# A change to a kernel

A Trainium2 kernel in raw Bass. Each change is traced through the code before it is run; then its result is given, and at the end why.

## The kernel

This version passes the check below. Parts that the changes do not touch are left out, as marked.

~~~python
import math
from contextlib import ExitStack
import concourse.bass as bass
from concourse import mybir
P = 128
F32 = mybir.dt.float32
I32 = mybir.dt.int32
U32 = mybir.dt.uint32
ALU = mybir.AluOpType
ACT = mybir.ActivationFunctionType
AX = mybir.AxisListType
EPS = 1e-5
GT = 4
GS = 4
LC = 7
AHEAD = 4
XF = 3
XP = 5
XR = 9
XW = 3
XY = 6
SCATTER_AT = 11
ADD_AT = 8
CONSTS = 17
FIRST_LIST = 4
LIST_STEP = 4
FINISH_GAP = 3.45
TILE_GAP = 1.75
def plan(NB, NG, NJ, NE):
    done_at = []
    for n in range(NB - 1):
        g = int((NG * GT * P * math.sqrt((NB - 1 - n) / NB) - 1024) // (GT * P))
        done_at.append(NG - 1 - max(g, 0))
    done_at.append(NG - 1)
    finish = []
    for n in range(NB - 1):
        finish.append(max(done_at[n] + 1, AHEAD + math.ceil(FINISH_GAP * n), finish[-1] + 3 if finish else 0))
    finish.append(NG)
    lists = []
    for n in [*range(FIRST_LIST, NB - 2, LIST_STEP), NB - 2]:
        lists.append((n, 2 * (n + 1) - (NE - 1)))
    lists.append((NB - 1, NJ))
    begin, list_of = [], []
    at = 0.0
    for c, (n, upto) in enumerate(lists):
        ready = finish[n] + SCATTER_AT + 2
        for j in range(len(begin), upto):
            at = max(at + (TILE_GAP if at < NG else 1.0), ready)
            begin.append(math.ceil(at))
            list_of.append(c)
    return done_at, finish, lists, begin, list_of
def build(nc, x, src, dst, w_self, w_neigh, b_gnn, gamma, beta, w_r, b_r, w1, b1, w2, b2, out):
    NP, D = x.shape
    NB = NP // P
    NT = src.shape[1]
    NG = NT // GT
    DK = D // P
    NE, _, H = w1.shape
    HK = H // P
    R = D + 2
    NJ = (2 * NP + NE * (P - 1)) // P
    CAP = NP + P
    LC_N = NB // LC
    assert NB % LC == 0 and NG % GS == 0 and NJ <= P and DK == 2 and NE == 8
    done_at, finish, lists, begin, list_of = plan(NB, NG, NJ, NE)
    END = begin[-1] + ADD_AT + 1
    table = nc.dram_tensor("feature_table", [NP, D], F32, kind="Internal").ap()
    rows_tab = nc.dram_tensor("expert_rows", [NE * CAP + P, R], F32, kind="Internal").ap()
    def load_values(engine, row, most, **check):
        return nc.values_load_multi_w_load_instructions(row, engines=[engine], min_val=0, max_val=most, **check)[1]
    unchecked = {"skip_runtime_bounds_check_because": "worked out on the chip from node numbers, within these bounds"}
    with ExitStack() as ctx:
        def sb(name, shape, dt=F32):
            return ctx.enter_context(nc.sbuf_tensor(name, shape, dt))
        def sem(name):
            return ctx.enter_context(nc.semaphore(name))
        bank = [ctx.enter_context(nc.psum_tensor(f"bank{i}", [P, 512], F32)) for i in range(8)]
        turned_b, hidden_b, result_b, sums_b, product_b, small_b = bank[2:8]
        heap = sb("heap", [P, NB * D])
        xs = heap[:, :].rearrange("p (b d) -> p b d", b=NB)
        w2_sb = heap[:, 0:HK * NE * D].rearrange("p (k e d) -> p k e d", k=HK, e=NE)
        behind = HK * NE * D
        w1_of = [heap[:, behind + s * DK * H:behind + (s + 1) * DK * H].rearrange("p (k h) -> p k h", k=DK) for s in range(XW)]
        behind += XW * DK * H
        hid = [heap[:, behind + s * H:behind + (s + 1) * H].rearrange("p (k t) -> p k t", k=HK) for s in range(2)]
# ... lines 86 to 97 left out
        b1_sb = sb("b1_sb", [P, NE, HK])
        b2_sb = sb("b2_sb", [P, NE, D])
# ... lines 100 to 107 left out
        half = sb("half", [P, 2])
        signs = sb("signs", [P, 2])
# ... lines 110 to 130 left out
        xf = [sb(f"xf{s}", [P, D]) for s in range(XF)]
# ... lines 132 to 135 left out
        normal_t = [sb(f"normal_t{s}", [P, DK, P]) for s in range(2)]
# ... lines 137 to 144 left out
        choice = [sb(f"choice{s}", [P, 2, NE]) for s in range(2)]
        both = [sb(f"both{s}", [P, NE]) for s in range(2)]
        lead = [sb(f"lead{s}", [P, 1]) for s in range(2)]
        share = [sb(f"share{s}", [P, 1]) for s in range(2)]
# ... lines 149 to 153 left out
        full_i = sb("full_i", [1, NE], I32)
        fresh = sb("fresh", [1, NE])
        upto = sb("upto", [1, NE + 1])
        handed = sb("handed", [1, NE])
        tile_0 = sb("tile_0", [1, NE + 1])
        tile_d = sb("tile_d", [1, NE])
        reach = sb("reach", [1, NJ, NE])
        list_f = sb("list_f", [1, 2, NJ])
        list_i = sb("list_i", [1, NJ, 2], I32)
        end_i = sb("end_i", [1, NE], I32)
        row = [sb(f"row{s}", [P, R]) for s in range(XR)]
        row_t = [sb(f"row_t{s}", [P, DK, P]) for s in range(2)]
        y_out = [sb(f"y_out{s}", [P, D]) for s in range(XY)]
        small_in, dst_in, src_in, w2_in, b_in = (sem(n) for n in ("small_in", "dst_in", "src_in", "w2_in", "b_in"))
        x_in = [sem(f"x_in{c}") for c in range(LC_N)]
        consts, agg_zero, ring_ones = (sem(n) for n in ("consts", "agg_zero", "ring_ones"))
        var_ready, root_ready, stats_ready, feat_ready = (sem(n) for n in ("var_ready", "root_ready", "stats_ready", "feat_ready"))
# ... lines 171 to 183 left out
                def one(n):
                    return sem(f"{name}_{n}")
                def ring_of(n, depth):
                    return [sem(f"{name}_{n}{s}") for s in range(depth if planned else 1)]
# ... lines 188 to 228 left out
            def slot(self, n, depth):
                return n % depth if self.planned else 0
            def use(self, n, depth):
                return n // depth + 1 if self.planned else n + 1
            def freed(self, n, depth):
                return max(n - depth + 1, 0) if self.planned else n
        main, again = Pass("p", True), Pass("r", False)
        block = ctx.enter_context(nc.Block())
        def nodes(t, b):
            return t[bass.ds(b * P, P), :]
        def in_slot(t):
            return [j for j in range(NJ) if begin[j] == t]
        def stage_in(t, k):
            return [n for n in range(NB) if finish[n] + k == t]
        list_at = {n: c for c, (n, upto_n) in enumerate(lists)}
        @block.sync
        def _(sp):
            def hold(s, v):
                if isinstance(v, int) and v == 0:
                    return
                sp.wait_ge(s, v)
                if not isinstance(v, int):
                    sp.sem_inc(gate_sp, 1)
# ... lines 252 to 272 left out
            def load_nodes(S, n, b):
                s = S.slot(n, XF)
                hold(S.normal, S.freed(n, XF))
                hold(S.x1_out[s], 16 * (S.use(n, XF) - 1))
                sp.dma_start(xf[s][:, :], nodes(x, b)).then_inc(S.node_in[s], 16)
                sp.dma_start(ff[s][:, :], nodes(table, b)).then_inc(S.node_in[s], 16)
            def store_x1(S, n, b):
                s = S.slot(n, XF)
                hold(S.x1_set, n + 1)
                sp.dma_start(nodes(out, b), xf[s][:, :]).then_inc(S.x1_out[s], 16)
            def all_placed(S, n):
                if S.planned:
                    for m in range(max(n - XP + 1, 0), n + 1):
                        sp.wait_ge(S.scattered[m % XP], 32 * (m // XP + 1))
                else:
                    sp.wait_ge(S.scattered[0], 32 * (n + 1))
            def close_lists(S, n_lists):
                sp.wait_ge(S.listed, n_lists)
                for e0 in range(0, NE, 4):
                    ends = load_values(mybir.EngineType.SP, end_i[0:1, e0:e0 + 4], NE * CAP - P, **unchecked)
                    for end in ends:
                        sp.dma_start(rows_tab[bass.ds(end, P), :], empty_row[:, :]).then_inc(S.ends_out, 16)
                sp.wait_ge(S.ends_out, 16 * NE)
            def load_tile(S, j):
                s, w = S.slot(j, XR), S.slot(j, XW)
                hold(S.y_added, 16 * S.freed(j, XR))
                hold(S.hidden, S.freed(j, XW))
                e, = load_values(mybir.EngineType.SP, list_i[0:1, bass.ds(j, 1), 0], NE - 1, **unchecked)
                at, = load_values(mybir.EngineType.SP, list_i[0:1, bass.ds(j, 1), 1], NE * CAP, **unchecked)
                sp.dma_start(row[s][:, :], rows_tab[bass.ds(at, P), :]).then_inc(S.row_in[s], 16)
                for k in range(DK):
                    sp.dma_start(w1_of[w][:, k, :], w1[bass.ds(e, 1), k * P:(k + 1) * P, :].rearrange("o p h -> p (o h)")).then_inc(S.w1_in[w], 16)
            load_nodes(main, 0, NB - 1)
            for k in range(HK):
                sp.dma_start(w2_sb[:, k, :, :], w2[:, k * P:(k + 1) * P, :].rearrange("e p d -> p e d")).then_inc(w2_in, 16)
            sp.dma_start(b1_sb[:, :, :], b1).then_inc(b_in, 16)
            sp.dma_start(b2_sb[:, :, :], b2.broadcast_to([P, NE * D]).rearrange("p (e d) -> p e d", e=NE)).then_inc(b_in, 16)
            seen = -1
            for t in range(END):
                for n in stage_in(t, 2):
                    store_x1(main, n, NB - 1 - n)
                for n in stage_in(t, -2):
                    if n:
                        load_nodes(main, n, NB - 1 - n)
                for j in in_slot(t + 2):
                    c = list_of[j]
                    if c > seen:
                        all_placed(main, lists[c][0])
                        if c == len(lists) - 1:
                            close_lists(main, c + 1)
                        sp.wait_ge(main.listed, c + 1)
                        seen = c
                    load_tile(main, j)
            sp.wait_ge(trash_out, 32)
            n_miss = sp.value_load(missed_i[0:1, 0:1], min_val=0, max_val=2 * NT * P)
            with sp.If(n_miss > 0):
                sp.wait_ge(edges_done, 1)
                load_nodes(again, 0, 0)
                store_x1(again, 0, 0)
                with sp.Fori(1, NB) as n:
                    load_nodes(again, n, n)
                    store_x1(again, n, n)
                all_placed(again, NB - 1)
                close_lists(again, 1)
                load_tile(again, 0)
                with sp.Fori(1, NJ) as j:
                    load_tile(again, j)
        @block.gpsimd
        def _(pool):
            def hold(s, v):
                if isinstance(v, int) and v == 0:
                    return
                pool.wait_ge(s, v)
                if not isinstance(v, int):
                    pool.sem_inc(gate_pool, 1)
# ... lines 348 to 353 left out
            pool.iota(rows_128[:, :], [[P, P]], base=0, channel_multiplier=0, **precise).then_inc(consts, 1)
            pool.memset(half[:, :], 0.5).then_inc(consts, 1)
            pool.memset(signs[:, 0:1], 0.5).then_inc(consts, 1)
            pool.memset(signs[:, 1:2], -0.5).then_inc(consts, 1)
            pool.memset(eps_2[:, :], EPS * EPS).then_inc(consts, 1)
# ... lines 359 to 370 left out
            def gather(t):
                g, q = NG - 1 - t, t % GS
                if t >= GS:
                    pool.wait_ge(summed, t - GS + 1)
                for i in range(GT):
                    k = g * GT + i
                    pool.indirect_dma_start(ring[:, q * GT + i, 0:D], None, table,
                                            bass.IndirectOffsetOnAxis(src_sb[:, k:k + 1], 0)).then_inc(gathered[q], 16)
            def scatter_rows(S, n):
                s = S.slot(n, XP)
                hold(S.second, n + 1)
                hold(S.rows_set, n + 1)
                for c in range(2):
                    pool.indirect_dma_start(rows_tab, bass.IndirectOffsetOnAxis(slot_i[s][:, c:c + 1], 0),
                                            rows[s][:, c, :], None).then_inc(S.scattered[s], 16)
            def x1_stored(S, n):
                if S.planned:
                    for m in range(max(n - XF + 1, 0), n + 1):
                        pool.wait_ge(S.x1_out[m % XF], 16 * (m // XF + 1))
                else:
                    pool.wait_ge(S.x1_out[0], 16 * (n + 1))
            def add_rows(S, j):
                hold(S.y_added, 16 * j)
                hold(S.y_set, j + 1)
                pool.indirect_dma_start(out, bass.IndirectOffsetOnAxis(row[S.slot(j, XR)][:, D + 1:R].bitcast(I32), 0),
                                        y_out[S.slot(j, XY)][:, :], None, compute_op=ALU.add).then_inc(S.y_added, 16)
            pool.wait_ge(src_in, 16)
            pool.wait_ge(table_out, 16 * LC_N)
            pool.wait_ge(ring_ones, 1)
            seen = -1
            for t in range(END):
                if t < NG:
                    gather(t)
                for n in stage_in(t, SCATTER_AT):
                    scatter_rows(main, n)
                for j in in_slot(t - ADD_AT):
                    if list_of[j] > seen:
                        seen = list_of[j]
                        x1_stored(main, lists[seen][0])
                        pool.wait_ge(trash_out, 32)
                    add_rows(main, j)
            pool.wait_ge(main.y_added, 16 * NJ)
            n_miss = pool.value_load(missed_i[0:1, 0:1], min_val=0, max_val=2 * NT * P)
            with pool.If(n_miss > 0):
# ... lines 415 to 420 left out
                                            bass.IndirectOffsetOnAxis(idx[:, 0:1], 0)).then_inc(m_gathered, 16)
                scatter_rows(again, 0)
                with pool.Fori(1, NB) as n:
                    scatter_rows(again, n)
                x1_stored(again, NB - 1)
                add_rows(again, 0)
                with pool.Fori(1, NJ) as j:
                    add_rows(again, j)
                pool.wait_ge(again.y_added, 16 * NJ)
        @block.scalar
        def _(act):
            def hold(s, v):
                if isinstance(v, int) and v == 0:
                    return
                act.wait_ge(s, v)
                if not isinstance(v, int):
                    act.sem_inc(gate_act, 1)
            for c in range(LC_N):
                lo, hi = c * LC, (c + 1) * LC
                act.wait_ge(var_ready, c + 1)
                act.activation(rstd[:, lo:hi], rstd[:, lo:hi], ACT.Sqrt).then_inc(root_ready, 1)
                act.wait_ge(stats_ready, c + 1)
                for b in range(lo, hi):
                    act.activation(xs[:, b, :], xs[:, b, :], ACT.Identity, bias=nmr[:, b:b + 1],
                                   scale=rstd[:, b:b + 1]).then_inc(feat_ready, 1)
            act.wait_ge(consts, CONSTS)
            act.wait_ge(small_in, 16 * 7)
            def copy_sums(S, n):
                hold(S.produced, S.freed(n, 2))
                hold(S.sums_turned, n + 1)
                act.copy(sums_t[S.slot(n, 2)][:, :, :], sums_b[:, :].rearrange("p (k t) -> p k t", k=2 * DK)).then_inc(S.sums_copied, 1)
            def root(S, n):
                s = S.slot(n, 2)
                hold(S.moments, n + 1)
                act.activation(nscale[s][:, :], nmv[s][:, 1:2], ACT.Sqrt, bias=eps_2[:, 0:1], scale=1.0 + EPS).then_inc(S.root, 1)
            def second_row(S, n):
                s = S.slot(n, XP)
                hold(S.normal, n + 1)
                act.copy(rows[s][:, 1, 0:D], rows[s][:, 0, 0:D]).then_inc(S.second, 1)
            def copy_normal(S, n):
                hold(S.routed, S.freed(n, 2))
                hold(S.normal_turned, n + 1)
                for k in range(DK):
                    last = act.activation(normal_t[S.slot(n, 2)][:, k, :], small_b[:, k * P:(k + 1) * P], ACT.Identity,
                                          bias=gb_sb[:, 1, k:k + 1], scale=gb_sb[:, 0, k:k + 1])
                last.then_inc(S.normal_copied, 1)
            def shares(S, n):
                s = S.slot(n, 2)
                hold(S.lead_set, n + 1)
                act.activation(share[s][:, :], lead[s][:, :], ACT.Tanh, scale=0.5).then_inc(S.shared, 1)
            def copy_row(S, j):
                s = S.slot(j, 2)
                hold(S.hidden, S.freed(j, 2))
                hold(S.row_turned, j + 1)
                for k in range(DK):
                    last = act.activation(row_t[s][:, k, :], turned_b[:, k * P:(k + 1) * P], ACT.Identity,
                                          bias=gb_sb[:, 1, k:k + 1], scale=gb_sb[:, 0, k:k + 1])
                last.then_inc(S.row_copied, 1)
            def gelu(S, j):
                s = S.slot(j, 2)
                hold(S.biased, j + 1)
                act.activation(hid[s], hid[s], ACT.Gelu).then_inc(S.gelu, 1)
            for t in range(END):
                for j in in_slot(t):
                    copy_row(main, j)
                for j in in_slot(t - 1):
                    gelu(main, j)
                for n in stage_in(t, 3):
                    copy_normal(main, n)
                for n in stage_in(t, 4):
                    shares(main, n)
                for n in stage_in(t, 1):
                    root(main, n)
                for n in stage_in(t, 2):
                    second_row(main, n)
                for n in stage_in(t, 0):
                    copy_sums(main, n)
            n_miss = act.value_load(missed_i[0:1, 0:1], min_val=0, max_val=2 * NT * P)
            with act.If(n_miss > 0):
                act.wait_ge(edges_done, 1)
                def finish_again(n):
                    copy_sums(again, n)
                    root(again, n)
                    second_row(again, n)
                    copy_normal(again, n)
                    shares(again, n)
                def tile_again(j):
                    copy_row(again, j)
                    gelu(again, j)
                finish_again(0)
                with act.Fori(1, NB) as n:
                    finish_again(n)
                tile_again(0)
                with act.Fori(1, NJ) as j:
                    tile_again(j)
        @block.tensor
        def _(pe):
            def hold(s, v):
                if isinstance(v, int) and v == 0:
                    return
                pe.wait_ge(s, v)
                if not isinstance(v, int):
                    pe.sem_inc(gate_pe, 1)
            pe.sem_inc(m_sum, 1)
            pe.wait_ge(consts, CONSTS)
            pe.wait_ge(base_ready, 1)
            pe.matmul(product_b[:, 0:NG], ones[0:1, :], base_f, start=True, stop=True).then_inc(base_bc, 1)
            pe.wait_ge(miss_sum, 1)
            pe.matmul(small_b[0:1, 0:1], n_missed[:, 0:1], ones[:, 0:1], start=True, stop=True).then_inc(miss_bc, 1)
            pe.wait_ge(small_in, 16 * 7)
            pe.wait_ge(ring_ones, 1)
            def turn(to, rows_of):
                for k in range(DK):
                    last = pe.transpose(to[:, k * P:(k + 1) * P], rows_of[:, k * P:(k + 1) * P], ident[:, :])
                return last
# ... lines 536 to 556 left out
            def product(S, n):
                t = sums_t[S.slot(n, 2)]
                hold(S.sums_copied, n + 1)
                hold(S.x1_set, S.freed(n, 1))
                for k in range(DK):
                    pe.matmul(product_b[:, D:2 * D], t[:, k, :], wn_sb[:, k, :], start=(k == 0), stop=(k == DK - 1))
                for k in range(DK):
                    pe.matmul(product_b[:, 0:D], t[:, DK + k, :], ws_sb[:, k, :], start=(k == 0), stop=False)
                pe.matmul(product_b[:, 0:D], ones[0:1, :], bg_sb[:, :], start=False, stop=True).then_inc(S.produced, 1)
            def turn_normal(S, n):
                hold(S.normal, n + 1)
                hold(S.acc_set, S.freed(n, 1))
                if S.planned and n - 1 in list_at:
                    pe.wait_ge(S.c_list, 12 * list_at[n - 1] + 1)
                turn(small_b, rows[S.slot(n, XP)][:, 0, :]).then_inc(S.normal_turned, 1)
            def router(S, n):
                hold(S.normal_copied, n + 1)
                for k in range(DK):
                    last = pe.matmul(small_b[:, D:D + NE], normal_t[S.slot(n, 2)][:, k, :], wr_sb[:, k, :],
                                     start=(k == 0), stop=(k == DK - 1))
                last.then_inc(S.routed, 1)
            def place(S, n):
                hold(S.chosen, n + 1)
                pe.matmul(small_b[:, D + 16:D + 16 + NE], upper[:, :], both[S.slot(n, 2)][:, :], start=True, stop=False)
                pe.matmul(small_b[:, D + 16:D + 16 + NE], ones[:, :], placed_so_far[:, :], start=False, stop=True).then_inc(S.placed, 1)
            def count(S, c, n):
                pe.wait_ge(S.acc_set, n + 1)
                if c:
                    pe.wait_ge(S.listed, c)
                pe.matmul(small_b[0:1, D + 32:D + 32 + NE], ones[:, 0:1], placed_so_far[:, :], start=True, stop=True).then_inc(S.counted, 1)
            def turn_row(S, j):
                hold(S.row_in[S.slot(j, XR)], 16 * S.use(j, XR))
                hold(S.row_copied, S.freed(j, 1))
                turn(turned_b, row[S.slot(j, XR)]).then_inc(S.row_turned, 1)
            def hidden(S, j):
                w = S.slot(j, XW)
                hold(S.row_copied, j + 1)
                hold(S.w1_in[w], 16 * DK * S.use(j, XW))
                hold(S.biased, S.freed(j, 1))
                for c in range(HK):
                    for k in range(DK):
                        last = pe.matmul(hidden_b[:, c * P:(c + 1) * P], w1_of[w][:, k, c * P:(c + 1) * P],
                                         row_t[S.slot(j, 2)][:, k, :], start=(k == 0), stop=(k == DK - 1))
                last.then_inc(S.hidden, 1)
            def results(S, j):
                s = S.slot(j, 2)
                hold(S.gelu, j + 1)
                hold(S.c_y, S.freed(j, 1))
                e, = load_values(mybir.EngineType.PE, list_i[0:1, bass.ds(j, 1), 0], NE - 1, **unchecked)
                for k in range(HK):
                    last = pe.matmul(result_b[:, 0:D], hid[s][:, k, :],
                                     w2_sb[:, k, bass.ds(e, 1), :].rearrange("p o d -> p (o d)"), start=(k == 0), stop=(k == HK - 1))
                last.then_inc(S.result, 1)
            for t in range(END):
                for j in in_slot(t):
                    turn_row(main, j)
                for j in in_slot(t - 1):
                    hidden(main, j)
                for n in stage_in(t, 6):
                    if n in list_at:
                        count(main, list_at[n], n)
                for n in stage_in(t, 5):
                    place(main, n)
                for n in stage_in(t, 4):
                    router(main, n)
                for n in stage_in(t, 3):
                    turn_normal(main, n)
                for n in stage_in(t, 1):
                    product(main, n)
                for j in in_slot(t - 2):
                    if j == 0:
                        pe.wait_ge(w2_in, 16 * HK)
                    results(main, j)
                for n in stage_in(t, 0):
# ... lines 631 to 635 left out
            with pe.If(n_miss > 0):
                with pe.Fori(0, NT) as t:
                    pe.wait_ge(m_gathered, 16 * (t + 1))
                    pe.sem_inc(gate_pe, 1)
                    with pe.Fori(0, NB) as w:
                        pe.wait_ge(m_hot, NB * t + w + 1)
                        pe.wait_ge(m_add, NB * t + w + 1)
                        pe.matmul(bank[0][:, 0:D + 1], onehot[:, 0, 0, :], ring[:, 0, :],
                                  start=True, stop=True).then_inc(m_sum, 1)
                pe.wait_ge(edges_done, 1)
                def finish_again(n):
                    turn_sums(again, n, n)
                    product(again, n)
                    turn_normal(again, n)
                    router(again, n)
                    place(again, n)
                def tile_again(j):
                    turn_row(again, j)
                    hidden(again, j)
                    results(again, j)
                finish_again(0)
                with pe.Fori(1, NB) as n:
                    finish_again(n)
                count(again, 0, NB - 1)
                pe.wait_ge(again.listed, 1)
                tile_again(0)
                with pe.Fori(1, NJ) as j:
                    tile_again(j)
        @block.vector
        def _(dve):
            def hold(s, v):
                if isinstance(v, int) and v == 0:
                    return
                dve.wait_ge(s, v)
                if not isinstance(v, int):
                    dve.sem_inc(gate_dve, 1)
            links = [0]
            def link(ins):
                links[0] += 1
                ins.then_inc(chain, 1)
                dve.wait_ge(chain, links[0])
            def linker(s, first, count):
                done = [0]
                def after(ins):
                    done[0] += 1
                    assert done[0] <= count
                    ins.then_inc(s, 1)
                    hold(s, first + done[0])
                return after
# ... lines 685 to 739 left out
            def one_hots(t):
                g, q = NG - 1 - t, t % GS
                if t >= GS:
                    dve.wait_ge(summed, t - GS + 1)
                dve.tensor_tensor(onehot[:, q, :, :], iota[:, :].unsqueeze(1).broadcast_to([P, GT, P]),
                                  target[:, g * GT:(g + 1) * GT].unsqueeze(2).broadcast_to([P, GT, P]),
                                  ALU.is_equal).then_inc(hot_ready, 1)
# ... lines 747 to 756 left out
            def degrees(S, n, b):
                s = S.slot(n, 2)
                after = linker(S.c_degree, 2 * n, 2)
                if S.planned:
                    dve.wait_ge(added, min(finish[n] + 1, NG))
                else:
                    dve.tensor_copy(sums_again, agg[:, bass.ds(b, 1), 0:D].rearrange("p o d -> p (o d)")).then_inc(S.sums_set, 1)
                after(dve.tensor_scalar(ninv[s][:, :], agg[:, bass.ds(b, 1), D], 1.0, None, ALU.max))
                after(dve.reciprocal(ninv[s][:, :], ninv[s][:, :]))
            def x1_sums(S, n):
                s, s2 = S.slot(n, XF), S.slot(n, 2)
                after = linker(S.c_sum, 2 * n, 2)
                hold(S.produced, n + 1)
                after(dve.scalar_tensor_tensor(out=xf[s][:, :], in0=product_b[:, D:2 * D], scalar=ninv[s2][:, 0:1], in1=xf[s][:, :],
                                               op0=ALU.mult, op1=ALU.add))
                dve.tensor_tensor(xf[s][:, :], xf[s][:, :], product_b[:, 0:D], ALU.add).then_inc(S.x1_set, 1)
                hold(S.x1_set, n + 1)
                after(dve.bn_stats(nstats[s2][:, :], xf[s][:, :]))
                dve.bn_aggr(nmv[s2][:, :], nstats[s2][:, :]).then_inc(S.moments, 1)
            def normal(S, n):
                s, s2, p = S.slot(n, XF), S.slot(n, 2), S.slot(n, XP)
                after = linker(S.c_scale, n, 1)
                hold(S.root, n + 1)
                after(dve.reciprocal(nscale[s2][:, :], nscale[s2][:, :]))
                hold(S.scattered[p], 32 * (S.use(n, XP) - 1))
                dve.tensor_scalar(rows[p][:, 0, 0:D], xf[s][:, :], nmv[s2][:, 0:1], nscale[s2][:, 0:1],
                                  ALU.subtract, ALU.mult).then_inc(S.normal, 1)
            def choose(S, n):
                s = S.slot(n, 2)
                after = linker(S.c_choose, 5 * n, 5)
                hold(S.routed, n + 1)
                after(dve.tensor_tensor(logits[s][:, :], small_b[:, D:D + NE], br_sb[:, :], ALU.add))
                after(dve.max(top[s][:, :], logits[s][:, :]))
                dve.tensor_tensor(lead[s][:, :], top[s][:, 0:1], top[s][:, 1:2], ALU.subtract).then_inc(S.lead_set, 1)
                after(dve.max_index(top_i[s][:, :], top[s][:, :], logits[s][:, :]))
                after(dve.tensor_copy(top_f[s][:, :], top_i[s][:, 0:2]))
                after(dve.tensor_tensor(choice[s][:, :, :], iota[:, 0:NE].unsqueeze(1).broadcast_to([P, 2, NE]),
                                        top_f[s][:, :].unsqueeze(2).broadcast_to([P, 2, NE]), ALU.is_equal))
                dve.tensor_tensor(both[s][:, :], choice[s][:, 0, :], choice[s][:, 1, :], ALU.add).then_inc(S.chosen, 1)
            def slots(S, n, b):
                s, s2 = S.slot(n, XP), S.slot(n, 2)
                after = linker(S.c_place, 3 * n, 3)
                hold(S.placed, n + 1)
                after(dve.tensor_tensor(places[:, :], small_b[:, D + 16:D + 16 + NE], caps[:, 0:NE], ALU.add))
                after(dve.tensor_tensor(chosen_place[:, :, :], choice[s2][:, :, :],
                                        places[:, :].unsqueeze(1).broadcast_to([P, 2, NE]), ALU.mult))
                dve.tensor_tensor(placed_so_far[:, :], placed_so_far[:, :], both[s2][:, :], ALU.add).then_inc(S.acc_set, 1)
                after(dve.tensor_reduce(slot_f[:, :], chosen_place[:, :, :], AX.X, ALU.add))
                dve.tensor_copy(slot_i[s][:, :], slot_f[:, :])
                dve.tensor_copy(rows[s][:, :, D + 1].bitcast(I32), node_i[:, bass.ds(b, 1)].broadcast_to([P, 2]))
                hold(S.shared, n + 1)
                dve.scalar_tensor_tensor(out=rows[s][:, :, D], in0=signs[:, :], scalar=share[s2][:, 0:1], in1=half[:, :],
                                         op0=ALU.mult, op1=ALU.add).then_inc(S.rows_set, 1)
            def hand_out(S, c, first, upto_n, whole):
                k = upto_n - first
                after = linker(S.c_list, 12 * c, 12)
                dve.wait_ge(S.counted, c + 1)
                counts = small_b[0:1, D + 32:D + 32 + NE]
                if whole:
                    dve.tensor_tensor(end_i[:, :], counts, caps[0:1, 0:NE], ALU.add)
                    after(dve.tensor_scalar(full_i[:, :], counts, float(P - 1), None, ALU.add))
                else:
                    after(dve.tensor_copy(full_i[:, :], counts))
                after(dve.tensor_scalar(full_i[:, :], full_i[:, :], 7, None, ALU.arith_shift_right))
                after(dve.tensor_tensor(fresh[:, :], full_i[:, :], handed[:, :], ALU.subtract))
                after(dve.tensor_tensor_scan(upto[:, 1:], ones[0:1, 0:NE], fresh[:, :], 0.0, ALU.mult, ALU.add))
                after(dve.tensor_scalar(upto[:, 1:], upto[:, 1:], float(k), None, ALU.min))
                after(dve.tensor_tensor(fresh[:, :], handed[:, :], upto[:, 0:NE], ALU.subtract))
                dve.tensor_tensor(handed[:, :], fresh[:, :], upto[:, 1:], ALU.add)
                dve.tensor_copy(tile_0[:, NE:], caps[0:1, NE:])
                after(dve.scalar_tensor_tensor(out=tile_0[:, 0:NE], in0=fresh[:, :], scalar=float(P), in1=caps[0:1, 0:NE],
                                               op0=ALU.mult, op1=ALU.add))
                dve.tensor_tensor(tile_d[:, :], tile_0[:, 1:], tile_0[:, 0:NE], ALU.subtract)
                after(dve.tensor_tensor(reach[:, 0:k, :], iota[0:1, 0:k].unsqueeze(2).broadcast_to([1, k, NE]),
                                        upto[:, 1:].unsqueeze(1).broadcast_to([1, k, NE]), ALU.is_ge))
                after(dve.tensor_reduce(list_f[:, 0, 0:k], reach[:, 0:k, :], AX.X, ALU.add))
                dve.tensor_scalar(list_i[:, first:upto_n, 0], list_f[:, 0, 0:k], float(NE - 1), None, ALU.min)
                after(dve.tensor_tensor(reach[:, 0:k, :], reach[:, 0:k, :], tile_d[:, :].unsqueeze(1).broadcast_to([1, k, NE]), ALU.mult))
                after(dve.tensor_reduce(list_f[:, 1, 0:k], reach[:, 0:k, :], AX.X, ALU.add))
                after(dve.scalar_tensor_tensor(out=list_f[:, 1, 0:k], in0=rows_128[:, 0:k], scalar=tile_0[:, 0:1], in1=list_f[:, 1, 0:k],
                                               op0=ALU.add, op1=ALU.add))
                dve.tensor_scalar(list_i[:, first:upto_n, 1], list_f[:, 1, 0:k], float(NE * CAP), None, ALU.min).then_inc(S.listed, 1)
            def expert(j):
                return load_values(mybir.EngineType.DVE, list_i[0:1, bass.ds(j, 1), 0], NE - 1, **unchecked)[0]
            def hidden_bias(S, j, e):
                hold(S.result, S.freed(j, 2))
                hold(S.hidden, j + 1)
                dve.tensor_tensor(hid[S.slot(j, 2)], hidden_b[:, :].rearrange("p (k t) -> p k t", k=HK),
                                  b1_sb[:, bass.ds(e, 1), :].rearrange("p o k -> p (o k)").unsqueeze(2).broadcast_to([P, HK, P]),
                                  ALU.add).then_inc(S.biased, 1)
            def weighted(S, j, e):
                y = y_out[S.slot(j, XY)]
                after = linker(S.c_y, j, 1)
                hold(S.y_added, 16 * S.freed(j, XY))
                hold(S.result, j + 1)
                after(dve.tensor_tensor(y[:, :], result_b[:, 0:D], b2_sb[:, bass.ds(e, 1), :].rearrange("p o d -> p (o d)"),
                                        ALU.add))
                dve.tensor_scalar(y[:, :], y[:, :], row[S.slot(j, XR)][:, D:D + 1], None, ALU.mult).then_inc(S.y_set, 1)
            one_hots(0)
            one_hots(1)
            of_tile = {}
            for t in range(END):
                if t < NG:
                    if t % GS == 0:
                        g = NG - 1 - t
# ... lines 862 to 866 left out
                for j in in_slot(t - 1):
                    if j == 0:
                        dve.wait_ge(b_in, 32)
                    dve.wait_ge(main.listed, list_of[j] + 1)
                    of_tile[j] = expert(j)
                    hidden_bias(main, j, of_tile[j])
                for n in stage_in(t, 6):
                    if n in list_at:
                        c = list_at[n]
                        hand_out(main, c, lists[c - 1][1] if c else 0, lists[c][1], c == len(lists) - 1)
                for n in stage_in(t, 5):
                    slots(main, n, NB - 1 - n)
                for n in stage_in(t, 4):
                    choose(main, n)
                for n in stage_in(t, 1):
                    x1_sums(main, n)
                for j in in_slot(t - 2):
                    weighted(main, j, of_tile.pop(j))
                if t < NG:
                    add_sums(t, blocks[GS - 1 - t % GS])
                for n in stage_in(t, 0):
                    degrees(main, n, NB - 1 - n)
            n_miss = dve.value_load(missed_i[0:1, 0:1], min_val=0, max_val=2 * NT * P)
            with dve.If(n_miss > 0):
                dve.wait_ge(main.y_added, 16 * NJ)
                with dve.Fori(0, NT) as t:
                    with dve.Fori(0, NB) as w:
# ... lines 894 to 900 left out
                        a = agg[:, bass.ds(w, 1), :].rearrange("p o d -> p (o d)")
                        dve.tensor_tensor(a, a, bank[0][:, 0:D + 1], ALU.add).then_inc(m_add, 1)
                        dve.wait_ge(m_add, NB * t + w + 2)
                dve.memset(placed_so_far[:, :], 0.0)
                dve.memset(handed[:, :], 0.0).then_inc(edges_done, 1)
                dve.wait_ge(edges_done, 1)
                def finish_again(n):
                    degrees(again, n, n)
                    x1_sums(again, n)
                    normal(again, n)
                    choose(again, n)
                    slots(again, n, n)
                def tile_again(j):
                    e = expert(j)
                    hidden_bias(again, j, e)
                    weighted(again, j, e)
                finish_again(0)
                with dve.Fori(1, NB) as n:
                    finish_again(n)
                hand_out(again, 0, 0, NJ, True)
                dve.wait_ge(again.listed, 1)
                tile_again(0)
                with dve.Fori(1, NJ) as j:
                    tile_again(j)
def kernel(x, src, dst, L0_gnn_W_self, L0_gnn_W_neigh, L0_gnn_b, L0_ffn_gamma, L0_ffn_beta, L0_ffn_Wr, L0_ffn_br,
           L0_ffn_W1, L0_ffn_b1, L0_ffn_W2, L0_ffn_b2):
    import numpy as np
    import concourse.bacc as bacc
    from concourse.bass_utils import run_bass_kernel_spmd
    n, d = x.shape
    lc = LC * P
    n_pad = -(-n // lc) * lc
    e_pad = -(-len(src) // (P * GT * GS)) * (P * GT * GS)
    def columns(a, fill):
        whole = np.full(e_pad, fill, a.dtype)
        whole[:len(a)] = a
        return np.ascontiguousarray(whole.reshape(-1, P).T)
    x_pad = np.zeros((n_pad, d), x.dtype)
    x_pad[:n] = x
    arrays = {
        "x": x_pad, "src": columns(np.asarray(src), 0), "dst": columns(np.asarray(dst), n_pad - 1),
        "w_self": L0_gnn_W_self, "w_neigh": L0_gnn_W_neigh, "b_gnn": np.reshape(L0_gnn_b, (1, -1)),
        "gamma": np.reshape(L0_ffn_gamma, (-1, P)).T, "beta": np.reshape(L0_ffn_beta, (-1, P)).T,
        "w_r": L0_ffn_Wr, "b_r": np.reshape(L0_ffn_br, (1, -1)),
        "w1": L0_ffn_W1, "b1": np.reshape(L0_ffn_b1, (len(L0_ffn_b1), -1, P)).transpose(2, 0, 1), "w2": L0_ffn_W2, "b2": np.reshape(L0_ffn_b2, (1, -1)),
    }
    nc = bacc.Bacc("TRN2", target_bir_lowering=False, num_devices=1)
    feeds, args = {}, {}
    for name, a in arrays.items():
        a = np.ascontiguousarray(a)
        feeds[f"in_{name}"] = a
        args[name] = nc.dram_tensor(f"in_{name}", a.shape, mybir.dt.from_np(a.dtype), kind="ExternalInput").ap()
    out = nc.dram_tensor("out", (n_pad + P, d), F32, kind="ExternalOutput").ap()
    build(nc, out=out, **args)
    got = run_bass_kernel_spmd(nc, [feeds], core_ids=[0]).results[0]["out"]
    return got[:n]
~~~

## The check

Each version is built for the chip and then run in the instruction-level simulator with its race detector on. The run must end, and the outputs must be finite and agree with the reference within bounds. A version can fail by a data race, a semaphore race, a deadlock, NaN or inf, wrong values, a read of memory that it has not written, or a refusal by the build. The simulator fills memory that was never written with NaN and refuses most reads of bytes that still belong to an earlier tile.

## Change 1, to the kernel above

~~~diff
--- before.py
+++ after.py
@@ -21,34 +21,39 @@
 XY = 6
 SCATTER_AT = 11
 ADD_AT = 8
+LATE_SCATTER_AT = 7
+LATE_ADD_AT = 5
 CONSTS = 17
 FIRST_LIST = 4
 LIST_STEP = 4
 FINISH_GAP = 3.45
 TILE_GAP = 1.75
-def plan(NB, NG, NJ, NE):
+def plan(NB, NG, NE):
     done_at = []
     for n in range(NB - 1):
         g = int((NG * GT * P * math.sqrt((NB - 1 - n) / NB) - 1024) // (GT * P))
         done_at.append(NG - 1 - max(g, 0))
     done_at.append(NG - 1)
-    finish = []
+    finish, scatter = [], []
     for n in range(NB - 1):
         finish.append(max(done_at[n] + 1, AHEAD + math.ceil(FINISH_GAP * n), finish[-1] + 3 if finish else 0))
+        scatter.append(finish[n] + (SCATTER_AT if n < NB - 4 else LATE_SCATTER_AT))
     finish.append(NG)
     lists = []
-    for n in [*range(FIRST_LIST, NB - 2, LIST_STEP), NB - 2]:
+    for n in [*range(FIRST_LIST, NB - 3, LIST_STEP), NB - 3]:
         lists.append((n, 2 * (n + 1) - (NE - 1)))
-    lists.append((NB - 1, NJ))
-    begin, list_of = [], []
+    lists.append((NB - 2, 2 * (NB - 1) + NE * (P - 1) // P))
+    begin, add, list_of = [], [], []
     at = 0.0
     for c, (n, upto) in enumerate(lists):
-        ready = finish[n] + SCATTER_AT + 2
+        ready = scatter[n] + 2
+        late = c >= len(lists) - 3
         for j in range(len(begin), upto):
-            at = max(at + (TILE_GAP if at < NG else 1.0), ready)
+            at = max(at + (1.0 if late else TILE_GAP), ready)
             begin.append(math.ceil(at))
+            add.append(begin[-1] + (LATE_ADD_AT if late else ADD_AT))
             list_of.append(c)
-    return done_at, finish, lists, begin, list_of
+    return done_at, finish, scatter, lists, begin, add, list_of
 def build(nc, x, src, dst, w_self, w_neigh, b_gnn, gamma, beta, w_r, b_r, w1, b1, w2, b2, out):
     NP, D = x.shape
     NB = NP // P
@@ -58,12 +63,14 @@
     NE, _, H = w1.shape
     HK = H // P
     R = D + 2
-    NJ = (2 * NP + NE * (P - 1)) // P
+    NJ_ALL = (2 * NP + NE * (P - 1)) // P
     CAP = NP + P
     LC_N = NB // LC
-    assert NB % LC == 0 and NG % GS == 0 and NJ <= P and DK == 2 and NE == 8
-    done_at, finish, lists, begin, list_of = plan(NB, NG, NJ, NE)
-    END = begin[-1] + ADD_AT + 1
+    assert NB % LC == 0 and NG % GS == 0 and NJ_ALL <= P and DK == 2 and NE == 8
+    done_at, finish, scatter, lists, begin, add, list_of = plan(NB, NG, NE)
+    NJ = len(begin)
+    DENSE = NG + 4
+    END = max(add[-1] + 1, DENSE + NE + 1)
     table = nc.dram_tensor("feature_table", [NP, D], F32, kind="Internal").ap()
     rows_tab = nc.dram_tensor("expert_rows", [NE * CAP + P, R], F32, kind="Internal").ap()
     def load_values(engine, row, most, **check):
@@ -157,10 +164,12 @@
         handed = sb("handed", [1, NE])
         tile_0 = sb("tile_0", [1, NE + 1])
         tile_d = sb("tile_d", [1, NE])
-        reach = sb("reach", [1, NJ, NE])
-        list_f = sb("list_f", [1, 2, NJ])
-        list_i = sb("list_i", [1, NJ, 2], I32)
+        reach = sb("reach", [1, NJ_ALL, NE])
+        list_f = sb("list_f", [1, 2, NJ_ALL])
+        list_i = sb("list_i", [1, NJ_ALL, 2], I32)
         end_i = sb("end_i", [1, NE], I32)
+        spread = [sb(f"spread{c}", [P, NE]) for c in range(2)]
+        two_shares = sb("two_shares", [P, 2])
         row = [sb(f"row{s}", [P, R]) for s in range(XR)]
         row_t = [sb(f"row_t{s}", [P, DK, P]) for s in range(2)]
         y_out = [sb(f"y_out{s}", [P, D]) for s in range(XY)]
@@ -233,6 +242,9 @@
             def freed(self, n, depth):
                 return max(n - depth + 1, 0) if self.planned else n
         main, again = Pass("p", True), Pass("r", False)
+        d_hidden, d_biased, d_gelu, d_result, d_sum, d_share, d_out = (
+            sem(n) for n in ("d_hidden", "d_biased", "d_gelu", "d_result", "d_sum", "d_share", "d_out"))
+        LAST = NB - 1
         block = ctx.enter_context(nc.Block())
         def nodes(t, b):
             return t[bass.ds(b * P, P), :]
@@ -240,6 +252,10 @@
             return [j for j in range(NJ) if begin[j] == t]
         def stage_in(t, k):
             return [n for n in range(NB) if finish[n] + k == t]
+        def routed_in(t, k):
+            return [n for n in stage_in(t, k) if n < LAST]
+        def dense_in(t):
+            return [e for e in range(NE) if DENSE + e == t]
         list_at = {n: c for c, (n, upto_n) in enumerate(lists)}
         @block.sync
         def _(sp):
@@ -293,6 +309,12 @@
                     for end in ends:
                         sp.dma_start(rows_tab[bass.ds(end, P), :], empty_row[:, :]).then_inc(S.ends_out, 16)
                 sp.wait_ge(S.ends_out, 16 * NE)
+            def load_w1(e):
+                w = (NJ + e) % XW
+                hold(main.hidden, min(NJ + e - XW + 1, NJ))
+                hold(d_hidden, max(e - XW + 1, 0))
+                for k in range(DK):
+                    sp.dma_start(w1_of[w][:, k, :], w1[e, k * P:(k + 1) * P, :]).then_inc(main.w1_in[w], 16)
             def load_tile(S, j):
                 s, w = S.slot(j, XR), S.slot(j, XW)
                 hold(S.y_added, 16 * S.freed(j, XR))
@@ -309,7 +331,7 @@
             sp.dma_start(b2_sb[:, :, :], b2.broadcast_to([P, NE * D]).rearrange("p (e d) -> p e d", e=NE)).then_inc(b_in, 16)
             seen = -1
             for t in range(END):
-                for n in stage_in(t, 2):
+                for n in routed_in(t, 2):
                     store_x1(main, n, NB - 1 - n)
                 for n in stage_in(t, -2):
                     if n:
@@ -323,7 +345,12 @@
                         sp.wait_ge(main.listed, c + 1)
                         seen = c
                     load_tile(main, j)
+            for e in range(NE):
+                load_w1(e)
+            sp.wait_ge(d_sum, 2 * NE)
+            sp.dma_start(nodes(out, 0), xf[LAST % XF][:, :]).then_inc(d_out, 16)
             sp.wait_ge(trash_out, 32)
+            sp.wait_ge(d_out, 16)
             n_miss = sp.value_load(missed_i[0:1, 0:1], min_val=0, max_val=2 * NT * P)
             with sp.If(n_miss > 0):
                 sp.wait_ge(edges_done, 1)
@@ -335,7 +362,7 @@
                 all_placed(again, NB - 1)
                 close_lists(again, 1)
                 load_tile(again, 0)
-                with sp.Fori(1, NJ) as j:
+                with sp.Fori(1, NJ_ALL) as j:
                     load_tile(again, j)
         @block.gpsimd
         def _(pool):
@@ -401,9 +428,10 @@
             for t in range(END):
                 if t < NG:
                     gather(t)
-                for n in stage_in(t, SCATTER_AT):
-                    scatter_rows(main, n)
-                for j in in_slot(t - ADD_AT):
+                for n in range(LAST):
+                    if scatter[n] == t:
+                        scatter_rows(main, n)
+                for j in [j for j in range(NJ) if add[j] == t]:
                     if list_of[j] > seen:
                         seen = list_of[j]
                         x1_stored(main, lists[seen][0])
@@ -424,9 +452,9 @@
                     scatter_rows(again, n)
                 x1_stored(again, NB - 1)
                 add_rows(again, 0)
-                with pool.Fori(1, NJ) as j:
+                with pool.Fori(1, NJ_ALL) as j:
                     add_rows(again, j)
-                pool.wait_ge(again.y_added, 16 * NJ)
+                pool.wait_ge(again.y_added, 16 * NJ_ALL)
         @block.scalar
         def _(act):
             def hold(s, v):
@@ -480,6 +508,9 @@
                 s = S.slot(j, 2)
                 hold(S.biased, j + 1)
                 act.activation(hid[s], hid[s], ACT.Gelu).then_inc(S.gelu, 1)
+            def dense_gelu(e):
+                act.wait_ge(d_biased, e + 1)
+                act.activation(hid[e % 2], hid[e % 2], ACT.Gelu).then_inc(d_gelu, 1)
             for t in range(END):
                 for j in in_slot(t):
                     copy_row(main, j)
@@ -489,9 +520,11 @@
                     copy_normal(main, n)
                 for n in stage_in(t, 4):
                     shares(main, n)
+                for e in dense_in(t):
+                    dense_gelu(e)
                 for n in stage_in(t, 1):
                     root(main, n)
-                for n in stage_in(t, 2):
+                for n in routed_in(t, 2):
                     second_row(main, n)
                 for n in stage_in(t, 0):
                     copy_sums(main, n)
@@ -511,7 +544,7 @@
                 with act.Fori(1, NB) as n:
                     finish_again(n)
                 tile_again(0)
-                with act.Fori(1, NJ) as j:
+                with act.Fori(1, NJ_ALL) as j:
                     tile_again(j)
         @block.tensor
         def _(pe):
@@ -607,6 +640,30 @@
                     last = pe.matmul(result_b[:, 0:D], hid[s][:, k, :],
                                      w2_sb[:, k, bass.ds(e, 1), :].rearrange("p o d -> p (o d)"), start=(k == 0), stop=(k == HK - 1))
                 last.then_inc(S.result, 1)
+            dense_hidden_b, dense_result_b = (hidden_b, bank[0]), (result_b, bank[1])
+            def dense_hidden(e):
+                w = (NJ + e) % XW
+                if e == 0:
+                    pe.wait_ge(main.normal_copied, NB)
+                    pe.wait_ge(main.biased, NJ)
+                pe.wait_ge(main.w1_in[w], 16 * DK * ((NJ + e) // XW + 1))
+                if e >= 2:
+                    pe.wait_ge(d_biased, e - 1)
+                for c in range(HK):
+                    for k in range(DK):
+                        last = pe.matmul(dense_hidden_b[e % 2][:, c * P:(c + 1) * P], w1_of[w][:, k, c * P:(c + 1) * P],
+                                         normal_t[LAST % 2][:, k, :], start=(k == 0), stop=(k == DK - 1))
+                last.then_inc(d_hidden, 1)
+            def dense_result(e):
+                pe.wait_ge(d_gelu, e + 1)
+                if e == 0:
+                    pe.wait_ge(main.c_y, NJ)
+                if e >= 2:
+                    pe.wait_ge(d_sum, 2 * (e - 1))
+                for k in range(HK):
+                    last = pe.matmul(dense_result_b[e % 2][:, 0:D], hid[e % 2][:, k, :], w2_sb[:, k, e, :],
+                                     start=(k == 0), stop=(k == HK - 1))
+                last.then_inc(d_result, 1)
             for t in range(END):
                 for j in in_slot(t):
                     turn_row(main, j)
@@ -615,10 +672,14 @@
                 for n in stage_in(t, 6):
                     if n in list_at:
                         count(main, list_at[n], n)
-                for n in stage_in(t, 5):
+                for n in routed_in(t, 5):
                     place(main, n)
                 for n in stage_in(t, 4):
                     router(main, n)
+                for e in dense_in(t):
+                    dense_hidden(e)
+                for e in dense_in(t - 1):
+                    dense_result(e)
                 for n in stage_in(t, 3):
                     turn_normal(main, n)
                 for n in stage_in(t, 1):
@@ -659,7 +720,7 @@
                 count(again, 0, NB - 1)
                 pe.wait_ge(again.listed, 1)
                 tile_again(0)
-                with pe.Fori(1, NJ) as j:
+                with pe.Fori(1, NJ_ALL) as j:
                     tile_again(j)
         @block.vector
         def _(dve):
@@ -852,6 +913,35 @@
                 after(dve.tensor_tensor(y[:, :], result_b[:, 0:D], b2_sb[:, bass.ds(e, 1), :].rearrange("p o d -> p (o d)"),
                                         ALU.add))
                 dve.tensor_scalar(y[:, :], y[:, :], row[S.slot(j, XR)][:, D:D + 1], None, ALU.mult).then_inc(S.y_set, 1)
+            dense_hidden_b, dense_result_b = (hidden_b, bank[0]), (result_b, bank[1])
+            def dense_shares():
+                s = LAST % 2
+                dve.wait_ge(main.chosen, NB)
+                dve.wait_ge(main.shared, NB)
+                after = linker(d_share, 0, 3)
+                after(dve.scalar_tensor_tensor(out=two_shares[:, :], in0=signs[:, :], scalar=share[s][:, 0:1], in1=half[:, :],
+                                               op0=ALU.mult, op1=ALU.add))
+                after(dve.tensor_scalar(spread[0][:, :], choice[s][:, 0, :], two_shares[:, 0:1], None, ALU.mult))
+                after(dve.scalar_tensor_tensor(out=spread[1][:, :], in0=choice[s][:, 1, :], scalar=two_shares[:, 1:2],
+                                               in1=spread[0][:, :], op0=ALU.mult, op1=ALU.add))
+            def dense_bias(e):
+                if e == 0:
+                    dve.wait_ge(main.result, NJ)
+                if e >= 2:
+                    dve.wait_ge(d_result, e - 1)
+                dve.wait_ge(d_hidden, e + 1)
+                dve.tensor_tensor(hid[e % 2], dense_hidden_b[e % 2][:, :].rearrange("p (k t) -> p k t", k=HK),
+                                  b1_sb[:, e, :].unsqueeze(2).broadcast_to([P, HK, P]), ALU.add).then_inc(d_biased, 1)
+            def dense_sum(e):
+                y = xf[LAST % XF][:, :]
+                if e:
+                    dve.wait_ge(d_sum, 2 * e)
+                dve.scalar_tensor_tensor(out=y, in0=b2_sb[:, e, :], scalar=spread[1][:, e:e + 1], in1=y,
+                                         op0=ALU.mult, op1=ALU.add).then_inc(d_sum, 1)
+                dve.wait_ge(d_sum, 2 * e + 1)
+                dve.wait_ge(d_result, e + 1)
+                dve.scalar_tensor_tensor(out=y, in0=dense_result_b[e % 2][:, 0:D], scalar=spread[1][:, e:e + 1], in1=y,
+                                         op0=ALU.mult, op1=ALU.add).then_inc(d_sum, 1)
             one_hots(0)
             one_hots(1)
             of_tile = {}
@@ -874,10 +964,16 @@
                     if n in list_at:
                         c = list_at[n]
                         hand_out(main, c, lists[c - 1][1] if c else 0, lists[c][1], c == len(lists) - 1)
-                for n in stage_in(t, 5):
+                for n in routed_in(t, 5):
                     slots(main, n, NB - 1 - n)
                 for n in stage_in(t, 4):
                     choose(main, n)
+                for e in dense_in(t):
+                    dense_bias(e)
+                    if e == 0:
+                        dense_shares()
+                for e in dense_in(t - 1):
+                    dense_sum(e)
                 for n in stage_in(t, 1):
                     x1_sums(main, n)
                 for j in in_slot(t - 2):
@@ -917,10 +1013,10 @@
                 finish_again(0)
                 with dve.Fori(1, NB) as n:
                     finish_again(n)
-                hand_out(again, 0, 0, NJ, True)
+                hand_out(again, 0, 0, NJ_ALL, True)
                 dve.wait_ge(again.listed, 1)
                 tile_again(0)
-                with dve.Fori(1, NJ) as j:
+                with dve.Fori(1, NJ_ALL) as j:
                     tile_again(j)
 def kernel(x, src, dst, L0_gnn_W_self, L0_gnn_W_neigh, L0_gnn_b, L0_ffn_gamma, L0_ffn_beta, L0_ffn_Wr, L0_ffn_br,
            L0_ffn_W1, L0_ffn_b1, L0_ffn_W2, L0_ffn_b2):
~~~

### Trace

1. Hunks in order:
 - `plan` gains `scatter` and `add`, drops `NJ`, and the last list ends at block NB-2. The last three lists are "late": step 1.0, add 5 slots after `begin`.
 - `build`: `NJ_ALL` sizes `reach`, `list_f`, `list_i`; `NJ = len(begin)`, `DENSE = NG + 4`; new `spread`, `two_shares`.
 - Semaphores `d_*`; helpers `routed_in`, `dense_in`.
 - SP: `load_w1`, a store of `xf[LAST % XF]` to `out`, a wait on `d_out`.
 - Pool: scatters at `scatter[n]`, adds at `add[j]`.
 - ACT: `dense_gelu`. PE: `dense_hidden`, `dense_result` on `hidden_b`/`bank[0]` and `result_b`/`bank[1]`. DVE: `dense_shares`, `dense_bias`, `dense_sum`.
 - The second pass counts to `NJ_ALL`.

2. Tile count. The last `upto` is `2 * (NB - 1) + NE * (P - 1) // P`; Python groups it as (8*127)//128 = 7. For NB-1 blocks the worst count is floor((256(NB-1)+1016)/128) = 2(NB-1)+7. The numbers agree, and the list lengths stay under `NJ_ALL`.

3. Scatter order. With a finish gap of 3 between NB-5 and NB-4, `scatter` gives f+11 and f+3+7 = f+10, so NB-4 is issued first. Does that hang? `scatter_rows` holds `S.second` and `S.rows_set`, fed by ACT and DVE, and its increments go to `S.scattered[n % 5]`. Two neighbouring blocks use different slots, and no wait inside asks for the earlier scatter. The swap is harmless.

4. Add order. Can the same swap happen for adds? `add_rows` contains `hold(S.y_added, 16 * j)` and then increments `S.y_added` by 16. So add j cannot pass until adds 0..j-1 have completed, and all of them are issued by the pool. The loop is `for j in [j for j in range(NJ) if add[j] == t]`, over rising t. If `add[j] < add[j-1]`, the pool waits at j for an add that stands behind it on its own queue.

5. The condition: at the first late tile, `begin[j] + 5 < begin[j-1] + 8`, that is, a begin gap below 3. The sizes are not printed but are bounded. With HK=4 (`hidden_b` is split into HK columns of P within 512), `w2_sb`, `w1_of` and `hid` need 8192+3072+1024 = 12288 = 48*256 heap columns, so NB >= 48. `NJ_ALL <= P` gives NB <= 60, and NB % 7 == 0 leaves 49 or 56.

6. `plan` for NB=49, lists 4, 8, ..., 44, 46, 47, late being 44, 46, 47. While the gap term rules, finish[n] = 4+ceil(3.45n) and ready = finish+13.
 - List 4: finish 18, ready 31, at 31, 32.75, 34.5.
 - List 8: finish 32, ready 45, eight tiles 45 to 57.25.
 - List 12: finish 46, ready 59, at 59 to 71.25.
 - List 16: ready 73, at 73 to 85.25. List 20: ready 86, at 87 to 99.25. From here each list takes 14 and the blocks arrive every 13.8, so the stream is limited by `at`, not by `ready`.
 - List 40: finish 142, ready 155, at 157 to 169.25, tiles j=67..74.
 - List 44 (late; 44 < NB-4 = 45, so scatter is 156+11): ready 169. at = max(169.25+1.0, 169) = 170.25.

7. So begin[74] = 170 and add[74] = 170+8 = 178; begin[75] = 171 and add[75] = 171+5 = 176. At t=176 the pool issues j=73 (begin 168, add 176), then j=75, whose `hold` asks `y_added >= 1200`. Only adds 0..73 have been issued, so the value tops out at 16*74 = 1184. Add 74 stands at t=178 on the same pool queue. Nothing else printed increments `main.y_added`. The pool never moves.

8. Could `done_at` widen the gap? For NB=49 and NG=196, done_at[44] = 195 - int((100352*2/7-1024)/512) = 195-54 = 141, so finish stays 156. A gap of 3 needs finish[44] near 160, so NG around 220. Finish 167 for block 47 by the gap term fits NG near 190 to 196. For NB=56, list 52 is the first late one: 52 = NB-4, ready 184+9 = 193, while list 48 ends at 197.25; at = 198.25, begins 198 and 199, adds 206 and 204. The swap appears there as well.

9. Who is held up by the pool: `load_tile` holds `y_added` with nine slots, so SP stops feeding tiles; DVE `weighted` stops at `XY` = 6. Then PE, ACT and DVE stall in turn. No engine can supply the missing add, so this is a closed wait.

10. Dense ordering, briefly, for NB=49 and NG=196. The last three lists run at 170.25..177.25, 178.25..181.25 and 182.25..197.25, so begin[-1] = 198. `hidden_bias` of that tile is at t=199; `dense_bias(0)` at DENSE=200 waits `main.result` for NJ, which PE issues at t=200 after `dense_hidden(0)`. `dense_hidden(0)` needs `biased` NJ, done at 199; the last `results` needs `c_y` of the tile before, weighted at 199. No cycle for this size. With NG=188, DENSE=192 precedes `hidden_bias` at 199 on DVE, and that would be a second hang.

11. Dense data. `dense_hidden` waits `normal_copied` NB before it reads `normal_t`, and the block's sums are long turned by then, so `bank[0]` and `bank[1]` are no longer needed by the adds (`add_sums`, `turn_sums` are partly left out). `dense_bias` waits `d_result` e-1 before rewriting `hid[e % 2]`, and PE waits `d_biased` e-1 and `d_sum` 2(e-1) before rewriting a bank. `two_shares` and `spread` are linked through `d_share`. `spread[1]` is ordered before `dense_sum` by the third link. `load_w1` holds `main.hidden` and `d_hidden` per slot. These close.

12. PE waits for the last block: `turn_normal(48)` needs `acc_set` 48, from blocks 0..47, and `c_list` for the last list, from `hand_out` at stage 6 of block 47. Both are issued earlier than stage 3 of block 48, so this chain closes.

13. Weighing: the add inversion follows from the plan alone and blocks on every schedule for the sizes that fit the heap and constants; only an NB=49 input with many more edges would avoid it. The dense-order hang is size dependent and of the same class. No race or wrong value was found. Forecast: the pool waits in `add_rows` for an add queued behind it, and the kernel hangs.

Verdict before the run: it deadlocks (chance of passing: 22 in 100).

### Result

The version deadlocked.

~~~text
DeadlockException: Deadlock detected!
simulate(): machine quiescent with 8 timeline(s) still parked — deadlock:
  Core 0: PL waits for an instruction of its own.
  The program has branches, so an instruction said to be still to come may never run.
  Core 0: PL is stuck at I-6189 (EventSemaphore, just before kernel.py:422): p_y_added (Sem173) is 1184 and must be >= 1200. PL I-6192 (DMACopy, kernel.py:422) would add 16, but comes 2 instructions after this wait, on the same engine; 28 more instructions would add to it.
  Core 0: DVE is stuck at I-24579 (EventSemaphore, just before kernel.py:815): summed (Sem132) is 177 and must be >= 178. PE I-14406 (Matmult, kernel.py:576) would add 1, but comes 4 instructions after I-14402, where PE is stuck; 18 more instructions would add to it.
  Core 0: PE is stuck at I-14402 (EventSemaphore, just before kernel.py:576): gathered1 (Sem128) is 2816 and must be >= 2880. PL I-6196 (DMACopy, kernel.py:404) would add 16, but comes 4 instructions after I-6189, where PL is stuck; 19 more instructions would add to it.
  Core 0: SP is stuck at I-2344 (EventSemaphore, just before kernel.py:77): p_y_added (Sem173) is 1184 and must be >= 1200. PL I-6192 (DMACopy, kernel.py:422) would add 16, but comes 2 instructions after I-6189, where PL is stuck; 28 more instructions would add to it.
  Core 0: ACT is stuck at I-7868 (Activation, kernel.py:504): p_row_turned (Sem166) is 82 and must be >= 83. PE I-14410 (Matmult, kernel.py:567) would add 1,
~~~

## Why change 1 failed

Another version passed the same check. Against the failing version:

~~~diff
--- before.py
+++ after.py
@@ -51,7 +51,7 @@
         for j in range(len(begin), upto):
             at = max(at + (1.0 if late else TILE_GAP), ready)
             begin.append(math.ceil(at))
-            add.append(begin[-1] + (LATE_ADD_AT if late else ADD_AT))
+            add.append(max(begin[-1] + (LATE_ADD_AT if late else ADD_AT), add[-1] if add else 0))
             list_of.append(c)
     return done_at, finish, scatter, lists, begin, add, list_of
 def build(nc, x, src, dst, w_self, w_neigh, b_gnn, gamma, beta, w_r, b_r, w1, b1, w2, b2, out):
~~~

In `add_rows`, `hold(S.y_added, 16 * j)` makes add j wait until adds 0 to j-1 have completed, and every add stands on the Pool queue in order of `add[j]`.

The changed plan uses `LATE_ADD_AT` = 5 for late tiles and 8 for the others. For NB=49, `begin[74]` = 170 gives `add[74]` = 178, while `begin[75]` = 171 gives 176. At slot 176 Pool issues add 73, then waits for 16*75 = 1200 before add 75. Adds 0 to 73 give 1184, and add 74 lies two slots further on.

The message matches: 1184 against 1200. One plus 28 adds remain, so NJ = 103 = 2*48+7. `gathered1` at 2816 is 44 gathers of 64, so the gather of slot 177 was never reached. I-6192, two instructions on, is likely add 75's own DMA. SP and PE follow from Pool.

The repair's `max(..., add[-1] if add else 0)` makes `add` non-decreasing. Add 75 moves to 178, behind 74 in j order. That is a cure.

In the earlier kernel the same hold was safe, because every add was `begin` plus 8. The rule comes from the code: a wait cannot be met from behind itself on an in-order queue. A chip would hang too; the Trainium skill's page on debugging hangs names unsatisfiable semaphore waits as a cause.

The trace in hindsight. Steps 4 to 7 decided it; 176, 1184 and 1200 match the message.

False: step 8, "Finish 167 for block 47 by the gap term fits NG near 190 to 196". At NG=196 `done_at[47]` = 169, so finish is 170; step 10's slots still hold, since `at` = 182.25 exceeds ready 179.

False: step 9, "DVE `weighted` stops". The message parks DVE on `summed`.

False: step 13, "only an NB=49 input"; more edges delay NB=56's `done_at` as well.

HK=4 and NG=196 were guesses. The counts now give NG=196: 177+19 `summed`, and 20 gather DMAs left on slot 1. Step 11's bank reuse rested partly on left-out lines. Step 10's hang for NG=188 is not run; the passing version keeps those lines.

To carry over. When a change gives items of one in-order queue different delays, and each item waits on a running count of all earlier ones, check at the first item with the shorter delay that the issue slots never go backwards.
